# A change to a kernel

A Trainium2 kernel in raw Bass. Each change is traced through the code before it is run; then its result is given, and at the end why.

## The inputs

The reference program's inputs, by name, type and shape:

~~~text
L0_attn_hidden_states: float32 [4, 256, 512]
L0_attn_w_qkv: float32 [768, 512]
L0_attn_b_qkv: float32 [768]
L0_attn_w_dense: float32 [512, 512]
L0_attn_b_dense: float32 [512]
L0_ffn_k0: bool [512, 512]
L0_ffn_s0: float32 []
L0_ffn_k1: bool [512, 512]
L0_ffn_s1: float32 []
L0_ffn_k2: bool [512, 512]
L0_ffn_s2: float32 []
L1_attn_Wq: float32 [4096, 512]
L1_attn_Wk: float32 [1024, 512]
L1_attn_Wv: float32 [1024, 512]
L1_attn_Wo: float32 [512, 4096]
L1_attn_Wg: float32 [4096, 512]
L1_attn_Win: float32 [32, 512]
L1_attn_dt_bias: float32 [32]
L1_attn_A_log_bias: float32 [32]
L1_attn_gnorm_w: float32 [128]
L1_ffn_qweight: int32 [8, 512, 16]
L1_ffn_lut4: float32 [512, 16]
L1_ffn_lut8: float32 [512, 256]
L1_ffn_bias: float32 [512]
L2_attn_attn_qkvw: float32 [512, 1536]
L2_attn_attn_qkvb: float32 [1536]
L2_attn_attn_ow: float32 [512, 512]
L2_attn_attn_ob: float32 [512]
L2_ffn_weight: float32 [512, 512]
L2_ffn_bias: float32 [512]
L2_ffn_lora_A: float32 [3, 16, 512]
L2_ffn_lora_B: float32 [3, 512, 16]
L2_ffn_lora_start_indices: int32 [4]
L3_attn_wq: float32 [512, 512]
L3_attn_wk: float32 [512, 512]
L3_attn_wv: float32 [512, 512]
L3_attn_wo: float32 [512, 512]
L3_ffn_qweight: float32 [512, 512]
L3_ffn_scale: float32 [512, 1]
~~~

## The kernel

This version passes the check below. Parts that the changes do not touch are left out, as marked.

~~~python
from contextlib import ExitStack
import concourse.bass as bass
from concourse import mybir
F32 = mybir.dt.float32
F32R = mybir.dt.float32r
BF16 = mybir.dt.bfloat16
I32 = mybir.dt.int32
U8 = mybir.dt.uint8
ALU = mybir.AluOpType
ACT = mybir.ActivationFunctionType
AX = mybir.AxisListType
ENG = mybir.EngineType
P = 128
BATCH, SEQ, DIM = 4, 256, 512
KT = DIM // P
TT = SEQ // P
HEADS, HD = 32, 16
HALF = HEADS // 2
STK = 64
VW = HD + 1
VWIN = 32
GROUPS, GH, LD = 8, 4, 128
# ... lines 23 to 26 left out
LAYERS = ["l0f", "l0a", "l0f", "l1f", "l1a", "l1f", "l2f", "l2a", "l2f", "l3f", "l3a", "l3e"]
FFN = {"l0f", "l1f", "l2f", "l3f", "l3e"}
STEPS = {k: 4 for k in LAYERS}
STEPS["l1a"] = GROUPS * BATCH
SOFTMAX = {
    "l0a": dict(kv=8, causal=True, rope=0, scale=1.0 / 16.0),
    "l2a": dict(kv=32, causal=False, rope=None, scale=0.25),
    "l3a": dict(kv=32, causal=True, rope=1, scale=0.25),
}
for c in SOFTMAX.values():
# ... lines 37 to 39 left out
    c["full"] = c["gqa"] == 1
    c["kslots"] = HALF if c["full"] else 2 * HALF // c["gqa"]
    c["turns"] = 4 if c["full"] else 3
    c["parts"] = ["q0", "k0", "q1", "k1", "v0", "v1"] if c["full"] else ["q0", "kv", "q1"]
    c["vuse"] = 2 if c["full"] else 1
OPENED = {"dvec": ("res", "ff", "mm"), "pec": ("pss",), "actc": ("lnb",), "poolc": ("fl", "tt")}
def _incs():
# ... lines 47 to 62 left out
    t["qe"] = {s: (0, 4 if SOFTMAX[s]["full"] else 3, 0) for s in soft if SOFTMAX[s]["rope"] is not None}
    t["qkv"] = {s: (0, len(SOFTMAX[s]["parts"]), 0) for s in soft}
# ... lines 65 to 70 left out
                 ("fh", 2), ("fl", 2)):
        t[n] = {"l1a": (0, k, 0)}
    t["gb"] = {"l1a": (32, 32, 0)}
    for names in OPENED.values():
        for n in names:
            t[n]["init"] = 1
    return t
def following(l, s):
    if l == len(LAYERS) - 1 and s >= 2:
        return None
    if s < BATCH - 1:
        return l, s + 1
    return (l + 1, 0) if LAYERS[l + 1] in FFN else None
# ... lines 84 to 89 stand in the diff
    n = c["turns"]
    turns = lambda o, part: [("c", b + o // 4, n * (o % 4) + k) for k in ((0, 1) if part == 0 else range(2, n))]
    part = lambda name, later=0: [("p", b + later, c["parts"].index(name))] if name in c["parts"] else []
    items = {
        0: [("m", b - 1, 3)] + turns(1, 0),
        1: turns(1, 1),
        2: part("q1"),
        3: [("x", b - 1, 2)] + part("k1"),
        4: [("m", b, 0)] + part("v0") + [("n", b, 0)],
        5: part("v1") + [("n", b, 1)],
        6: turns(2, 0),
        7: [("x", b - 1, 3)] + turns(2, 1),
        8: [("m", b, 1)] + turns(3, 0),
        9: [("o", b - 1, 0)] + turns(3, 1),
        10: [("o", b - 1, 1)] + part("q0", 1),
        11: [("x", b, 0)] + part("k0", 1) + part("kv", 1),
        12: [("m", b, 2), ("r", b - 1, 0)],
        13: [("r", b - 1, 1)],
# ... lines 108 to 113 stand in the diff
    return items
def works(c):
    return [w for slot in range(FIRST_SLOT, LAST_SLOT) for w in extras(c, slot)]
# ... lines 117 to 122 stand in the diff
    return 1 if b == BATCH - 1 else 1 - b % 2
INCS = _incs()
CHAINS = {}
def layers(steps, pre):
    for l, kind in enumerate(LAYERS):
        pre(l)
        if kind == "l1a":
            steps["l1a"](l)
            continue
        if kind in SOFTMAX:
            steps["softmax"](l)
            continue
        steps["l0f" if kind == "l0f" else "ffn"](l)
class Ledger:
    def __init__(self, incs):
        self.incs, self.tally = incs, {}
    def start(self, name, layer):
        total = self.incs[name].get("init", 0)
        for k in LAYERS[:layer]:
# ... lines 142 to 144 left out
    def at(self, name, layer, step, k):
        a, b, _ = self.incs[name].get(LAYERS[layer], (0, 0, 0))
# ... lines 147 to 149 left out
    def behind(self, name, layer, k):
        a, b, _ = self.incs[name].get(LAYERS[layer], (0, 0, 0))
        return self.start(name, layer) + a + b * STEPS[LAYERS[layer]] + k
    def check(self):
        for name, by in self.incs.items():
            for l in [None, *range(len(LAYERS))]:
                if l is None:
                    want = by.get("init", 0)
                else:
                    a, b, c = by.get(LAYERS[l], (0, 0, 0))
                    want = a + b * STEPS[LAYERS[l]] + c
                got = self.tally.get((name, "init" if l is None else l), 0)
                assert want == got, (name, l, "table", want, "program", got)
def build(nc, dram, out, chains):
    ctx = ExitStack()
    with ctx:
        def sem(name):
            return ctx.enter_context(nc.semaphore(name))
        def sb(name, cols, dt=F32, parts=P):
            return ctx.enter_context(nc.sbuf_tensor(name, [parts, cols], dt))
        S = {n: sem("s_" + n) for n in [*INCS, *(
            "x_in consts pads cload u8load l1load wload0 wload1 wprep0 wprep1 wdq wdqT wdqE idx dtr winS sp1 spa gin gmm gready gtT gstore osto "
            "poolc dvec actc pec").split()]}
        led = Ledger(INCS)
        class Eng:
            def __init__(self, eng, chain):
                self.e, self.chain, self.k = eng, chain, 0
                self.l, self.s, self.part = None, 0, "pre"
# ... lines 178 to 182 left out
            def to(self, layer, step=0, part="step"):
                self.l, self.s, self.part = layer, step, part
            def value(self, name, k):
                if self.l is None:
                    return k
                if self.part == "pre":
                    return led.before(name, self.l, k)
                if self.part == "post":
                    return led.behind(name, self.l, k)
                return led.at(name, self.l, self.s, k)
            def need(self, name, k):
                v = self.value(name, k)
                if v > 0:
                    self.e.wait_ge(S[name], v)
            def wait(self, s_, v):
                self.e.wait_ge(s_, v)
            def need_layer(self, name, layer):
                self.e.wait_ge(S[name], led.start(name, layer + 1))
            def sig(self, ins, name, n=1):
                ins.then_inc(S[name], n)
                kind = "init" if self.l is None else self.l
                led.tally[(name, kind)] = led.tally.get((name, kind), 0) + n
                return ins
            def link(self, ins):
                ins.then_inc(S[self.chain], 1)
                self.k += 1
                self.e.wait_ge(S[self.chain], self.k)
        x = sb("x", 8 * DIM)[:, :].rearrange("p (t d) -> p t d", d=DIM)
        xTs = sb("xT", 2 * 2 * KT * SEQ, F32R)[:, :]
# ... lines 212 to 232 left out
        fa = sb("fa", 10448)[:, :]
# ... lines 234 to 240 left out
        mrow = sb("mrow", SEQ, F32R)[:, :]
        o = [0]
        def take(n):
            o[0] += n
            assert o[0] <= 10448, o
            return fa[:, o[0] - n:o[0]]
        class Views:
            def __init__(self, c, rings, ks_at, vv_at, ce_at, ln_at):
                cut = lambda at, n: fa[:, at:at + n]
                self.qT, self.kT = (r.rearrange("p (o h t) -> p o h t", o=4, t=SEQ) for r in rings)
                self.qs = cut(0, 2048).rearrange("p (t h c) -> p t h c", t=TT, h=HALF)
                self.ks = cut(ks_at, TT * c["kslots"] * STK).rearrange("p (t h c) -> p t h c", t=TT, c=STK)
                self.pt = cut(4096, 2048).rearrange("p (r n) -> p r n", r=4)
                n = TT * c["kv"] * VW
                self.vflat = [cut(vv_at + s * (n + VWIN - VW), n + VWIN - VW) for s in range(2)]
                self.vv = [v[:, 0:n].rearrange("p (t h c) -> p t h c", t=TT, c=VW) for v in self.vflat]
                self.ce, self.ln = cut(ce_at, 512), cut(ln_at, DIM)
# ... lines 258 to 264 stand in the diff
        lgb = take(1024)
        ldd = take(1024)
        ldx = take(512)
        lM = take(1536)
        lsg = take(1024)
        lrs = take(1024)
        lk = take(256)
        lv = take(256)
        lsq = lM[:, 0:1024]
        lrope = take(512).rearrange("p (c t) -> p c t", c=2)
        o2 = [0]
        def col(n, view=small):
            o2[0] += n
            assert o2[0] <= 320
# ... lines 279 to 306 left out
        def pair(region, at, k, n):
            hi = region[:, at:at + k * n].rearrange("p (k n) -> p k n", n=n)
            lo = region[:, at + k * n:at + 2 * k * n].rearrange("p (k n) -> p k n", n=n)
# ... lines 310 to 316 left out
        wqkv = {k: pair(wC, 0, KT, c["wide"]) for k, c in SOFTMAX.items()}
        wo = {k: pair(wC, 2 * KT * c["wide"], KT, DIM) for k, c in SOFTMAX.items()}
        wq1 = pair(wC, 0, KT, DIM)
        wkv1 = pair(wC, 4096, KT, 256)
        wg1 = pair(wC, 6144, KT, DIM)
        wo1 = pair(wC, 10240, GH, DIM)
        fhl = wC[:, 14336:16384].rearrange("p (s c h t) -> p s c h t", s=2, c=TT, h=GH)
        spare = xn.rearrange("p t n -> p (t n)")
        GG, DT, WX = (spare[:, i * 256:(i + 1) * 256].rearrange("p (t h) -> p t h", h=HEADS) for i in range(3))
        winr = lM[:, 0:128].rearrange("p (k h) -> p k h", k=KT)
        winh = fhl[:, 0].rearrange("p c h t -> p (c h t)")[:, 0:128].rearrange("p (k h) -> p k h", k=KT)
        winl = fhl[:, 0].rearrange("p c h t -> p (c h t)")[:, 128:256].rearrange("p (k h) -> p k h", k=KT)
        dtb = lM[:, 128:192].rearrange("p (a h) -> p a h", a=2)
        aneg = lM[:, 192:224]
        s1, s2, s3, s4, s5 = (lq[:, i * 256:(i + 1) * 256] if i < 4 else ltmp[:, 0:256] for i in range(5))
        gT = ltmp[:, 256:512].rearrange("p (c t) -> p c t", c=2)
        g16 = ltmp[:, 256:512].rearrange("p (n i) -> p n i", i=16)
# ... lines 334 to 340 stand in the diff
        views = {
            "l0a": Views(SOFTMAX["l0a"], (rt, kT_l0a), 2048, 6144, 3584, 3072),
            "l2a": Views(SOFTMAX["l2a"], (rt, wB), 2048, 6144, 8864, 8352),
            "l3a": Views(SOFTMAX["l3a"], (rt, wA[:, 0:4096]), 2048, 6144, 8864, 8352),
        }
        by_tiles = lambda ap: ap.rearrange("p (t h d) -> p t h d", t=TT, d=HD)
        views["l0a"].qf, views["l0a"].kf = by_tiles(fa[:, 8768:9280]), by_tiles(dq[:, 5888:6144])
        views["l0a"].tmp = by_tiles(views["l0a"].ln)
        views["l3a"].qf, views["l3a"].kf, views["l3a"].tmp = (by_tiles(rotated[:, at:at + 512]) for at in (0, 512, 1024))
        idx = dq[:, 0:2048].rearrange("p (o n) -> p o n", o=4)
        bits = dq[:, 2048:4096].bitcast(I32)
        dqacc = (dq[:, 4608:5120], dq[:, 4096:4608])
        dqtmp, qw = dq[:, 5120:5632], dq[:, 5632:5888].bitcast(I32)
# ... lines 354 to 359 left out
        def stacks(V, c, k, at, o=None):
            if not k:
                return V.qs[:, :, :, at:at + HD]
            if o is None:
                return V.ks[:, :, :, at:at + HD]
            return V.ks.rearrange("p t (h a) c -> p t h a c", a=2)[:, :, :, o, at:at + HD]
        def source(V, c, hh, k, bank):
            if c["rope"] is None:
# ... lines 368 to 370 left out
            return V.kf if c["full"] else V.kf[:, :, 4 * hh:4 * hh + 4, :]
        def turned_to(V, c, k):
            o, i = divmod(k, c["turns"])
            if c["full"]:
# ... lines 375 to 377 left out
            return V.kT[:, o], lambda ap: ap.rearrange("p (h n) -> p h n", n=SEQ)
        def emptied(E, l, c, w):
            what, b, k = w
            E.to(l, b)
            if what == "p":
                part = c["parts"][k]
                if part[0] == "v":
                    E.need("ve", k - 3)
                elif c["rope"] is None:
                    E.need("sd", k + 1)
                    E.need("sl", k + 1)
                else:
                    E.need("qe", k + 1)
                    if part == "kv":
                        E.need("ve", 1)
            elif what == "c":
                E.need("td" if k % 2 else "te", k // 2 + 1)
            else:
                if what == "w":
                    E.wait(S["wdqE"], 2 * k + 2)
                    return
                name = {"m": "me", "x": "cn", "n": "xT", "o": "ol", "r": "res"}[what]
                E.need(name, k + 1)
        def dve_pre(E, dve):
            def softmax_pre(l):
# ... lines 403 to 412 stand in the diff
                    softmax_pre(l)
                if l == 7:
                    E.need_layer("gb", 4)
                    E.need_layer("res", 6)
                    softmax_pre(l)
                if l == 10:
                    E.need_layer("res", 9)
                    softmax_pre(l)
            return pre
        def pe_pre(E, pe):
            def pre(l):
                if l == 3:
                    pe.wait_ge(S["wdqE"], 8)
# ... lines 426 to 428 left out
        def chunks_of(name, pr):
            src = dram[name]
            h, l = (v.rearrange("p k n -> p (k n)") for v in pr)
            return [(src[:, c:c + 512], "split", h[:, c:c + 512], l[:, c:c + 512]) for c in range(0, h.shape[1], 512)]
        def scaled_chunks(name, pr):
            src = dram[name]
            h, l = (v.rearrange("p k n -> p (k n)") for v in pr)
            return [(src[:, 2 * c:2 * c + 512], "scaled", h[:, c:c + 256], l[:, c:c + 256]) for c in range(0, h.shape[1], 256)]
        def bias_chunks(name, view):
            n = dram[name].shape[0]
# ... lines 439 to 472 left out
        def chunks_ready(e, m, i=None):
            for slot in range(2):
                n = (m + 1 - slot) // 2
                e.wait_ge(wprep[slot], n if i is None else i * (NG // 2) + n)
# ... lines 477 to 481 left out
        def group_split(E, e, i, c):
            if i is None:
# ... lines 484 to 489 left out
        def _(sp):
            for b in range(BATCH):
                sp.dma_start(x[:, 2 * b:2 * b + 2, :], dram["x"][b].rearrange("(t p) d -> p t d", p=P)).then_inc(S["x_in"], 16)
                if b == 0:
                    sp.dma_start(fa[:, 2048:2048 + 3 * 512].bitcast(I32), dram["k_l0f"]).then_inc(S["u8load"], 16)
# ... lines 495 to 508 left out
            for b in range(BATCH):
                sp.wait_ge(S["res"], led.at("res", 11, b, 2))
# ... lines 511 to 513 left out
        def _(pool):
# ... lines 515 to 570 left out
                    n = first[who] + c
                    prepare(ch, n % 2, 16 * (n // 2 + 1), n)
            def newton(l, n):
                u = n % 2
                v, y, a, r, mu = (fnw[:, u, i, :] for i in range(5))
                E.to(l, n)
                E.need("mv", 1)
                E.need("xn", -2)
                E.sig(pool.tensor_scalar(mu, fmv[:, u, :, 0], -1.0, None, ALU.mult), "rn")
                for i in range(3):
                    E.link(pool.tensor_tensor(a, y, y, ALU.mult))
                    E.link(pool.tensor_tensor(a, a, v, ALU.mult))
                    E.link(pool.tensor_scalar(a, a, -0.5, 1.5, ALU.mult, ALU.add))
# ... lines 584 to 593 stand in the diff
                if ot >= 2:
                    pool.wait_ge(S["wdqT"], ot - 1)
                E.link(pool.tensor_scalar(acc, idx[:, ot, :], 0.0, lut[:, ot, 0:1], ALU.is_equal, ALU.mult))
                for c in range(1, 16):
                    E.link(pool.tensor_scalar(dqtmp, idx[:, ot, :], float(c), lut[:, ot, c:c + 1], ALU.is_equal, ALU.mult))
                    ins = pool.tensor_tensor(acc, acc, dqtmp, ALU.add)
                    if c < 15:
                        E.link(ins)
                ins.then_inc(S["wdq"], 1)
                pool.wait_ge(S["wdq"], 3 + ot + 1)
            E.need_layer("res", 1)
            for dst, src in ((winr, dram["win"]), (dtb, dram["dtb"]), (lrope, dram["lrope"])):
                pool.dma_start(dst, src).then_inc(S["l1load"], 16)
# ... lines 607 to 612 left out
            E.need_layer("res", 2)
# ... lines 614 to 623 left out
            def group(g, i):
                def main(b):
                    E.to(L, g * BATCH + b)
                    if b == 0:
                        pool.wait_ge(S["gready"], 3)
                        if i is not None:
                            E.need("dex", 0)
                        E.link(pool.tensor_copy(gs_, GG[:, :, g * GH:(g + 1) * GH]))
                    E.need("gb", 0)
# ... lines 633 to 640 left out
                at = 0 if i is None else 4
                for b in range(BATCH):
                    main(b)
                    if b == BATCH - 1:
                        nextw(b, at, at + 4, "pq", 1)
                    if b or i is not None:
                        tail(g * BATCH + (b - 1))
                    if b == 0 and i is not None:
                        nextw(-1, 0, 4, "out", 2)
                nextw(3, at + 4, at + 6, "pk", 1)
                nextw(3, at + 6, at + 10, "pg", 1)
            group(0, None)
            for g in range(1, GROUPS):
                group(g, g - 1)
            tail(GROUPS * BATCH - 1)
            newton(5, 0)
            straight("b2f")
            E.need_layer("res", 4)
# ... lines 659 to 664 stand in the diff
            E.need_layer("res", 7)
# ... lines 666 to 671 stand in the diff
            for n in range(3):
                newton(11, n)
        @block.scalar
        def _(act):
            E = Eng(act, "actc")
            E.begin()
            def ln_hi(slot, k0=0):
                for t in range(TT):
                    E.need("lnT", k0 + t + 1)
                    E.sig(act.activation(xT(slot, 0)[:, :, t * P:(t + 1) * P],
                                         PS[:, 6 + t, :].rearrange("p (k n) -> p k n", k=KT), ACT.Copy), "xh")
            def centre(l, n):
                u, nb = n % 2, (n + 1) % BATCH
# ... lines 685 to 692 left out
                E.need("rr", 1)
                for t in range(TT):
                    E.need("xc", t + 1)
                    E.sig(act.activation(xnb[u][:, t, :], xnb[u][:, t, :], ACT.Copy, scale=fnw[:, u, 3, t:t + 1]), "xn")
            def first_norm(l):
                if l == 0 or LAYERS[l - 1] not in FFN:
                    centre(l, 0)
            def next_norm(l, b):
                if following(l, b):
                    centre(*following(l, b))
            def l0f(l):
                def hidden(b, m):
                    full, raw_, hi = (("h1", "h1r", "h1h"), ("h2", "h2r", "h2h"))[m]
# ... lines 706 to 712 stand in the diff
                                             scale=scl[:, m:m + 1]), hi)
                first_norm(l)
                for b in range(BATCH):
                    if has_norm(l, b):
                        scaled(l, b)
                    hidden(b, 0)
                    E.to(l, b)
                    ln_hi((b + 1) % 2)
                    next_norm(l, b)
                    hidden(b, 1)
            def ffn(l):
                first_norm(l)
                for b in range(BATCH):
                    if LAYERS[l] == "l2f":
                        E.to(l, b)
                        E.need("lt", 1)
                        E.need("tm", 0)
                        E.sig(act.activation(lraw, PS[:, 4 + b % 2, 0:SEQ], ACT.Copy, scale=lmask[:, b:b + 1]), "lr")
                        E.sig(act.activation(lin[0], PS[:, 4 + b % 2, 0:SEQ], ACT.Copy, scale=lmask[:, b:b + 1]), "lh")
                    if not has_norm(l, b):
                        continue
                    scaled(l, b)
                    E.to(l, b)
                    ln_hi((b + 1) % 2)
                    next_norm(l, b)
# ... lines 738 to 744 stand in the diff
                    for j in range(2):
                        E.need("s2f", 2 * i + j + 1)
                        if j == 0:
                            E.need("pv", 4 * (i // 2))
                        E.sig(act.activation(V.pt[:, 2 * (i % 2) + j, 0:cols], PS[:, j, 0:cols], ACT.Exp, scale=c["scale"]), "pt")
                def evict_values(slot):
                    b, i = divmod(slot, 16)
                    E.to(l, b)
                    E.need("pv", 2 * i + 2)
                    E.need("ct", i // 4)
                    E.sig(act.activation(V.ce, PS[:, 6, :], ACT.Copy), "ce")
                def heads_of(b, hh, k, bank):
                    E.to(l, b)
                    E.need("tf", 2 * c["turns"] * hh)
                    src = source(V, c, hh, k, bank)
                    copies = range(2) if k and not c["full"] else [None]
                    for at, name in ((0, "sh"), (16 if k else 32, "sd")):
                        for a_ in copies:
                            ins = act.activation(stacks(V, c, k, at, a_).bitcast(F32R), src, ACT.Copy)
                        E.sig(ins, name)
                def project(b, k, bank):
                    part = c["parts"][k]
# ... lines 767 to 776 stand in the diff
                        heads_of(b, 0, 1, None)
                        return
                    heads_of(b, int(part[1]), int(part[0] == "k"), bank)
                    if part == "q1" and not c["full"]:
                        heads_of(b, 1, 1, None)
                def work(what, b, k):
                    bank = work_bank(c, what, b, k)
                    E.to(l, b)
                    if what == "p":
                        project(b, k, bank)
                    elif what == "c" and k % 2 == 0:
                        dst, view = turned_to(V, c, k)
                        E.need("tf", k + 1)
                        E.sig(act.activation(dst, view(PS[:, bank, :]), ACT.Copy), "te")
                    elif what == "m":
                        E.need("mt", k + 1)
                        E.need("mr", 32 * k)
                        E.sig(act.activation(mrow[0:8, :], PS[0:8, bank, 0:SEQ], ACT.Copy), "me")
# ... lines 795 to 812 left out
            def l1a(l):
# ... lines 814 to 826 left out
                def load_rows(g, b):
                    for t in range(TT):
                        src = gd[2 * b + t, g * GH:(g + 1) * GH, :].rearrange("h i -> (h i)").partition_broadcast(P)
                        E.sig(act.dma_start(lgb[:, t * 512:(t + 1) * 512], src), "gb", 16)
# ... lines 831 to 845 left out
                def group(g, first_group):
                    def decay(b):
                        E.to(l, g * BATCH + b)
                        E.need("dsel", 1)
                        for t in range(TT):
                            for h in range(GH):
                                at = (t * GH + h) * P
                                ins = act.activation(ldd[:, at:at + P], ldd[:, at:at + P], ACT.Exp, bias=gs_[:, 2 * b + t, h:h + 1])
# ... lines 854 to 894 left out
        def _(dve):
# ... lines 896 to 921 left out
            def add_res(b, banks, factor):
                for t in range(TT):
                    E.need("out", t + 1)
                    xs = x[:, xt(b, t), :]
                    if factor is None:
# ... lines 927 to 930 left out
            def moments(l, n):
                u, nb = n % 2, (n + 1) % BATCH
                made = (l if n < BATCH - 1 else l + 1) - 1
                if made >= 0:
                    E.to(made, nb)
# ... lines 936 to 945 left out
                E.link(dve.tensor_scalar(v, fmv[:, u, :, 1], EPS, None, ALU.add))
                E.sig(dve.tensor_scalar(y.bitcast(I32), v.bitcast(I32), -0.5, MAGIC, ALU.mult, ALU.add), "mv")
            def first_norm(l):
                if l == 0 or LAYERS[l - 1] not in FFN:
                    moments(l, 0)
            def next_norm(l, b):
                if following(l, b):
                    moments(*following(l, b))
            def l0f(l):
                def hidden(b, m):
                    raw_, hi, lo = (("h1r", "h1h", "h1l"), ("h2r", "h2h", "h2l"))[m]
                    E.to(l, b)
                    for j in range(2):
# ... lines 959 to 965 stand in the diff
                    hidden(b, 0)
                    E.to(l, b)
                    ln_lo((b + 1) % 2)
                    next_norm(l, b)
                    if b:
                        E.to(l, b - 1)
                        add_res(b - 1, (4, 5), scl[:, 3:4])
                    hidden(b, 1)
                E.to(l, BATCH - 1)
                add_res(BATCH - 1, (4, 5), scl[:, 3:4])
            def ffn(l):
                first_norm(l)
                for b in range(BATCH):
                    if LAYERS[l] == "l2f":
# ... lines 980 to 982 left out
                        E.sig(dve.tensor_tensor(lin[1], lraw, f32(lin[0]), ALU.subtract), "tm")
# ... lines 984 to 988 left out
            def codes(ot, part):
# ... lines 990 to 992 left out
                for s in range(4 * part, 4 * part + 4):
                    ins = dve.tensor_scalar(bits4[:, :, :, s], words, s, 1, ALU.logical_shift_right, ALU.bitwise_and)
                E.link(ins)
                if part == 7:
# ... lines 997 to 1000 left out
            def softmax(l):
                c, V = SOFTMAX[LAYERS[l]], views[LAYERS[l]]
# ... lines 1003 to 1041 left out
                def rotate(dst, src):
                    nh = src.shape[2]
                    tv = V.tmp[:, :, 0:nh, :]
                    cos, sin = ropes[:, c["rope"], :, 0:1, :], ropes[:, c["rope"], :, 1:2, :]
# ... lines 1046 to 1048 left out
                    E.sig(dve.tensor_tensor(dst, dst, tv, ALU.add), "qe")
                def rests(b, n):
                    hh, k = divmod(n, 2)
                    E.to(l, b)
                    E.need("sd" if c["rope"] is None else "sh", n + 1)
                    part = c["parts"].index(("k" if k else "q") + str(hh)) if c["rope"] is None else None
                    src = source(V, c, hh, k, None if part is None else work_bank(c, "p", b, part))
                    for a_ in range(2) if k and not c["full"] else [None]:
                        ins = dve.tensor_tensor(stacks(V, c, k, 32 if k else 16, a_).bitcast(F32R), src, stacks(V, c, k, 0, a_), ALU.subtract)
                    E.sig(ins, "sl")
                def project(b, k, bank):
                    part = c["parts"][k]
                    if part[0] == "v":
                        return
                    if c["rope"] is None:
# ... lines 1064 to 1070 stand in the diff
                        rotate(V.kf, PS[:, bank, :].rearrange("p (t a h d) -> p t a h d", t=TT, a=2, d=HD)[:, :, 0])
                        return
                    hh = int(part[1])
                    E.need("sd", 2 * hh)
                    E.need("sl", 2 * hh)
                    if V.tmp is not None and c["rope"] == 0:
                        E.need("lnT", 0)
                    rotate(V.qf if part[0] == "q" else V.kf, by_tiles(PS[:, bank, :]))
                def work(what, b, k):
                    bank = work_bank(c, what, b, k)
                    E.to(l, b)
                    if what == "p":
                        project(b, k, bank)
# ... lines 1084 to 1096 left out
                    elif what == "x":
# ... lines 1098 to 1100 left out
                        pc = PS[:, bank, :].rearrange("p (t h c) -> p t h c", t=TT, c=VWIN)
                        r4 = rcp.rearrange("p t (h a) -> p t h a", a=1)
                        E.link(dve.reciprocal(r4, pc[:, :, :, HD:VW]))
# ... lines 1104 to 1110 left out
                for slot in range(FIRST_SLOT, LAST_SLOT):
# ... lines 1112 to 1114 left out
                    if c["rope"] is not None and i in late and 0 <= b + late[i][0] < BATCH:
# ... lines 1116 to 1126 left out
            def l1a(l):
# ... lines 1128 to 1131 left out
                E.need_layer("res", 3)
# ... lines 1133 to 1184 left out
                def group(g, i):
                    first_group = i is None
                    def rope(dst, src, n):
                        cosv, sinv = lrope[:, 0:1, :], lrope[:, 1:2, :]
                        dv, tv = (z.rearrange("p (h t) -> p h t", t=SEQ) for z in (dst, ltmp[:, 0:n * SEQ]))
                        dve.tensor_tensor(dv, src, cosv.broadcast_to([P, n, SEQ]), ALU.mult)
                        dve.tensor_tensor(tv[0:64], src[64:128], sinv[64:128].broadcast_to([64, n, SEQ]), ALU.mult)
                        E.link(dve.tensor_tensor(tv[64:128], src[0:64], sinv[0:64].broadcast_to([64, n, SEQ]), ALU.mult))
                        return dve.tensor_tensor(dv, dv, tv, ALU.add)
                    def queries(b):
# ... lines 1195 to 1201 left out
                        E.sig(rope(lq, PS[:, 0:2, :].rearrange("p a (h t) -> p (a h) t", t=SEQ), GH), "rq")
                    def keys(b):
# ... lines 1204 to 1206 left out
                        E.link(rope(lk, PS[:, 2:3, 0:SEQ], 1))
# ... lines 1208 to 1214 left out
                    def products(b):
# ... lines 1216 to 1218 left out
                        for j, bank in enumerate((0, 1, 5)):
                            E.need("ps", j + 1)
                            for h in range(GH):
                                at = h * P
                                d = ldd[:, j * 512 + at:j * 512 + at + P] if j < 2 else ldx[:, at:at + P]
                                w = dts[:, 2 * b + j, h:h + 1] if j < 2 else wxs[:, 2 * b, h:h + 1]
                                ins = dve.scalar_tensor_tensor(lM[:, j * 512 + at:j * 512 + at + P], PS[:, bank, at:at + P], w, d,
                                                               ALU.mult, ALU.mult)
                            E.sig(ins, "mm")
                    at = 0 if i is None else 4
                    for b in range(BATCH):
                        queries(b)
                        if b == BATCH - 1:
                            group_split(E, dve, i, at + 1)
                        keys(b)
                        if b == BATCH - 1:
                            group_split(E, dve, i, at + 3)
                        if b or not first_group:
                            finish(g * BATCH + (b - 1))
                        if b == BATCH - 1:
                            group_split(E, dve, i, at + 5)
# ... lines 1240 to 1247 left out
                    group_split(E, dve, i, at + 7)
                    group_split(E, dve, i, at + 9)
# ... lines 1250 to 1255 left out
                E.need_layer("res", 4)
# ... lines 1257 to 1263 left out
            for m in range(3):
                for k in range(KT):
# ... lines 1266 to 1268 left out
                    if k == KT - 1:
                        ins.then_inc(S["wdq"], 1)
# ... lines 1271 to 1278 left out
        def _(pe):
# ... lines 1280 to 1291 left out
            def rows(slot, t, w, c0, n, bias=None, ks=KT):
                r = [(xT(slot, a)[:, k, t * P:(t + 1) * P], w[b_][:, k, c0:c0 + n])
                     for k in range(ks) for a, b_ in ((0, 0), (1, 0), (0, 1))]
                return r + ([(ones65[0:65, :], bias[0:65, :])] if bias is not None else [])
# ... lines 1296 to 1303 left out
            def l0f(l):
                def hidden(b, m):
                    E.to(l, b)
                    for ft in range(KT):
                        src = (lambda k, s: xT(b % 2, s)[:, k, :]) if m == 0 else (lambda k, s: hid[:, 0, s, k, :])
                        ins = product(PS[:, 2 * m + ft // 2, (ft % 2) * SEQ:(ft % 2 + 1) * SEQ],
# ... lines 1310 to 1332 left out
            def ffn(l):
                kind = LAYERS[l]
                w = {"l1f": w1f, "l2f": w2f, "l3f": w3f, "l3e": w3f}[kind]
                bias = {"l1f": bias_l1f, "l2f": bias_l2f, "l3f": None, "l3e": None}[kind]
                for b in range(BATCH):
                    u = b % 2
                    E.to(l, b)
                    E.need("res", 0 if b == 0 and LAYERS[l - 1] not in FFN else -2)
                    if kind == "l2f":
                        E.need("xT", 0)
                        E.sig(product(PS[:, 4 + u, 0:SEQ], [(wla[a][:, k, :], xT(u, s)[:, k, :])
# ... lines 1344 to 1357 left out
            def softmax(l):
                c, V, w = SOFTMAX[LAYERS[l]], views[LAYERS[l]], wqkv[LAYERS[l]]
                bias = None if LAYERS[l] == "l3a" else bias_attn
                E.to(l, 0)
                E.need("res", 0)
                def take(*item):
                    n = c["nth"][item]
                    if n >= 3:
                        emptied(E, l, c, c["works"][n - 3])
                    E.to(l, item[1])
                    return work_bank(c, *item)
                def project(b, k):
                    bank = take("p", b, k)
                    part = c["parts"][k]
                    E.need("xT", 0)
                    if part[0] == "v":
                        t = int(part[1])
                        ins = product(PS[:, bank, :], rows(b % 2, t, w, 1024, DIM, None if bias is None else bias[:, 1024:1024 + DIM]))
                    else:
                        c0 = {"q": 0, "k": DIM}[part[0]] + (0 if part == "kv" else int(part[1]) * 256)
                        for t in range(TT):
                            ins = product(PS[:, bank, t * 256:(t + 1) * 256],
                                          rows(b % 2, t, w, c0, 256, None if bias is None else bias[:, c0:c0 + 256]))
                    E.sig(ins, "qkv")
                def stacked(b, k):
# ... lines 1383 to 1387 left out
                    for n in range(4):
                        if c["full"]:
                            stack, t, pair = (V.ks if i % 2 else V.qs), i // 2, 4 * (o_ % 2) + n
                        elif i < 2:
                            stack, t, pair = V.qs, i, 4 * (o_ % 2) + n
                        else:
                            stack, t, pair = V.ks, n % 2, 2 * (o_ % 2) + n // 2
# ... lines 1395 to 1397 left out
                def turned(what, b, k):
                    bank = take(what, b, k)
                    if what == "w":
                        pe.wait_ge(S["wdq"], 3 + k + 1)
# ... lines 1402 to 1411 left out
                    elif what == "x":
                        E.need("ce", k + 1)
                        for t in range(TT):
                            for a_ in range(2):
                                ins = pe.transpose(PS[:, bank, (2 * t + a_) * P:(2 * t + a_ + 1) * P],
                                                   V.ce[:, a_ * SEQ + t * P:a_ * SEQ + (t + 1) * P], ident)
# ... lines 1418 to 1428 left out
                def outputs(b, t):
                    bank = take("r", b, t)
                    E.need("ol", 2)
                    bo = None if bias is None else bias[:, c["wide"]:c["wide"] + DIM]
                    E.sig(product(PS[:, bank, :], rows(out_slot(b), t, wo[LAYERS[l]], 0, DIM, bo)), "out")
                def first(slot):
                    b, i = divmod(slot, 16)
                    o_, pr = divmod(i, 4)
                    kp = pr if c["full"] else pr // 2
# ... lines 1438 to 1443 left out
                    for t in range(TT):
                        nk = P * (t + 1) if c["causal"] else SEQ
                        at = 0 if t == 0 else (P if c["causal"] else SEQ)
                        for j in range(2):
                            ins = pe.matmul(PS[:, 2 + j, at:at + nk], V.qT[64 * j:64 * j + 48, o_, pr, t * P:(t + 1) * P],
# ... lines 1449 to 1452 left out
                def second(slot):
                    b, i = divmod(slot, 16)
                    o_, pr = divmod(i, 4)
                    kp = pr if c["full"] else pr // 2
                    q1 = P if c["causal"] else 0
                    wide = 2 * SEQ - q1
# ... lines 1459 to 1463 left out
                    for j in range(2):
                        pe.matmul(PS[:, j, 0:SEQ], V.kT[64 * j:64 * j + 49, o_, kp, 0:P], V.qT[64 * j:64 * j + 49, o_, pr, :],
                                  start=not c["causal"], stop=False, skip_group_check=True)
                    for j in range(2):
                        E.sig(pe.matmul(PS[:, j, SEQ:wide], V.kT[64 * j:64 * j + 49, o_, kp, P:SEQ], V.qT[64 * j:64 * j + 49, o_, pr, q1:SEQ],
                                        start=False, stop=True, skip_group_check=True), "s2f")
                def masked(slot):
# ... lines 1471 to 1478 left out
                    for at, mask, on in ((0, mask_kq, LAG <= slot < LAG + 64), (2, mask_qk, 0 <= slot < 64)):
                        for j in range(2 if on else 0):
                            pe.matmul(PS[:, at + j, :].rearrange("p (a k) -> p a k", a=2)[:, :, 0:P], identb,
                                      mask.rearrange("p (a k) -> p a k", a=1).broadcast_to([P, 2, P]), start=True, stop=False,
                                      skip_group_check=True)
                def values(quad):
                    b, n = divmod(quad, 8)
                    o_, at = n // 2, n % 2 * SEQ
                    E.to(l, b)
                    E.need("pt", 4 * n + 4)
                    if n == 0:
                        E.need("ve", c["vuse"])
                    if n % 2 == 0:
                        E.need("ce", o_)
                    for kt in range(TT):
                        q0 = P if kt and c["causal"] else 0
                        for j in range(4):
                            w0 = kt * c["kv"] * VW + (4 * n + j) // c["gqa"] * VW
                            ins = pe.matmul(PS[VWIN * j:VWIN * (j + 1), 6, at + q0:at + SEQ], V.vflat[b % 2][:, w0:w0 + VWIN],
                                            V.pt[:, j, kt * SEQ:kt * SEQ + SEQ - q0], start=(kt == 0), stop=(kt == TT - 1),
                                            skip_group_check=True)
                            if kt == TT - 1:
                                E.sig(ins, "pv")
                for slot in range(FIRST_SLOT, LAST_SLOT):
                    if slot % 2 == 0 and 8 <= slot <= 70:
                        values((slot - 8) // 2)
# ... lines 1505 to 1519 left out
            def l1a(l):
                E.to(l, 0, "pre")
                E.need_layer("res", 3)
# ... lines 1523 to 1548 left out
                def outputs(step, rows_split=None):
                    E.to(l, step)
                    if rows_split is not None:
# ... lines 1552 to 1557 left out
                def group(g, i):
                    def weights(b, upto):
                        if b == 0:
                            chunks_ready(pe, (first["g0"] if i is None else first["loop"] - 10) + upto, i)
                    def wide(bank0, w, b):
                        for h in range(GH):
                            ins = product(PS[:, bank0 + h // 2, (h % 2) * SEQ:(h % 2 + 1) * SEQ],
# ... lines 1565 to 1572 left out
                    def keys(b):
                        E.to(l, g * BATCH + b)
                        weights(b, 6)
                        if b or i is not None:
                            pe.wait_ge(S["res"], led.at("res", l, g * BATCH + (b - 1), 0))
                        product(PS[:, 2, 0:SEQ], [(wkv1[a][:, k, 0:P], xT(b, s)[:, k, :])
                                                  for k in range(KT) for a, s in ((0, 0), (1, 0), (0, 1))])
                        for t in range(TT):
                            ins = product(PS[:, 2, SEQ + t * P:SEQ + (t + 1) * P], rows(b, t, wkv1, P, P))
# ... lines 1582 to 1587 left out
                    def scores(b):
# ... lines 1589 to 1591 left out
                        q4 = lq.rearrange("p (h t) -> p h t", t=SEQ)
# ... lines 1593 to 1595 left out
                    def values(b):
                        E.to(l, g * BATCH + b)
                        E.need("mm", 3)
                        E.need("ff", 0)
                        pe.matmul(PS[:, 7, :], lv[:, P:2 * P], lM[:, 512:1024], start=True, stop=False)
                        E.sig(pe.matmul(PS[:, 7, :], lv[:, 0:P], lM[:, 1024:1536], start=False, stop=True), "py")
                        E.need("res", 0)
                        E.sig(pe.matmul(PS[:, 6, :], lv[:, 0:P], lM[:, 0:512], start=True, stop=True), "py")
                    for b in range(BATCH):
                        queries(b)
                        if b or i is not None:
# ... lines 1607 to 1610 left out
                        if b or i is not None:
                            split_ = (first["g0"] + 14 if i is None else first["loop"] + 4, i) if b == 1 else None
                            outputs(g * BATCH + (b - 1), split_)
                        values(b)
# ... lines 1615 to 1624 left out
            pe.wait_ge(S["wdq"], 3)
# ... lines 1626 to 1628 left out
def _tiles(w):
    k, n = w.shape[0] // P, w.shape[1]
# ... lines 1631 to 1637 left out
def kernel(**inputs):
# ... lines 1639 to 1642 left out
    I = {k: np.asarray(v) for k, v in inputs.items()}
# ... lines 1644 to 1681 left out
    r = np.stack([_rope_table(np, 1000000.0, HD, SEQ, True), _rope_table(np, 10000.0, HD, SEQ, True)])
    A["ropes"] = r.reshape(2, TT, P, 2, HD).transpose(2, 0, 1, 3, 4)
    A["lrope"] = _rope_table(np, 10000.0, LD, SEQ, False).transpose(2, 1, 0)
# ... lines 1685 to 1687 left out
    def program(chains):
        nc = _bacc.Bacc("TRN2", target_bir_lowering=False, num_devices=1)
        arrays, dram = {}, {}
        for name, a in A.items():
            a = np.ascontiguousarray(a)
            arrays[f"in_{name}"] = a
            dram[name] = nc.dram_tensor(f"in_{name}", a.shape, _mybir.dt.from_np(a.dtype), kind="ExternalInput").ap()
        dram["scratch_G"] = nc.dram_tensor("scratch_G", (8, HEADS, P), _mybir.dt.float32, kind="Internal").ap()
        out = nc.dram_tensor("out_0", (BATCH, SEQ, DIM), _mybir.dt.float32, kind="ExternalOutput").ap()
# ... lines 1697 to 1701 left out
~~~

## The check

Each version is built for the chip and then run in the instruction-level simulator with its race detector on. The run must end, and the outputs must be finite and agree with the reference within bounds. A version can fail by a data race, a semaphore race, a deadlock, NaN or inf, wrong values, a read of memory that it has not written, or a refusal by the build. The simulator fills memory that was never written with NaN and refuses most reads of bytes that still belong to an earlier tile.

## Change 1, to the kernel above

~~~diff
--- before.py
+++ after.py
@@ -84,6 +84,7 @@
 def has_norm(l, s):
     return l < len(LAYERS) - 1 or s < BATCH - 1
 FIRST_SLOT, LAG, LAST_SLOT = -6, 6, 78
+EARLY_V = {-4: "v0", -3: "v1"}
 WEIGHT_SLOTS = {26: 0, 37: 1, 49: 2, 61: 3}
 def extras(c, slot):
     b, i = divmod(slot, 16)
@@ -108,6 +109,10 @@
         14: turns(4, 0),
         15: [("x", b, 1)] + turns(4, 1),
     }[i]
+    if c["full"] and slot in EARLY_V:
+        items = part(EARLY_V[slot], 1)
+    if c["full"] and b == 0:
+        items = [w for w in items if w[0] != "p" or c["parts"][w[2]] not in EARLY_V.values()]
     items = [w for w in items if 0 <= w[1] < BATCH]
     if not c["full"] and slot in WEIGHT_SLOTS:
         items.append(("w", 0, WEIGHT_SLOTS[slot]))
@@ -117,6 +122,9 @@
 for c in SOFTMAX.values():
     c["works"] = works(c)
     c["nth"] = {w: n for n, w in enumerate(c["works"])}
+def made(c, b, k):
+    order = [w[2] for w in c["works"] if w[0] == "p" and w[1] == b]
+    return order.index(k) + 1
 def work_bank(c, *w):
     return (4, 5, 7)[c["nth"][w] % 3]
 def out_slot(b):
@@ -258,7 +266,7 @@
                 self.qf = self.kf = self.tmp = None
         xn = fa[:, 9424:10448].rearrange("p (t n) -> p t n", t=TT)
         xnb = (xn, fa[:, 7168:8192].rearrange("p (t n) -> p t n", t=TT))
-        hraw = fa[:, 0:2 * 1024].rearrange("p (a n) -> p a n", a=2)
+        hraw = {l: fa[:, at:at + 2 * 1024].rearrange("p (a n) -> p a n", a=2) for l, at in ((0, 4096), (2, 0))}
         o[0] = 0
         lq = take(1024)
         ltmp = take(1024)
@@ -334,7 +342,7 @@
         gsum = ltmp[:, 512:528].rearrange("p (c n) -> p c n", c=2)
         gdT = s1.rearrange("p (c t) -> p c t", c=2)
         GGf, DTf, WXf = (spare[:, i * 256:(i + 1) * 256] for i in range(3))
-        lraw = fa[:, 0:SEQ]
+        lraw = fa[:, 4096:4096 + SEQ]
         lin = (rt[:, 0:SEQ], rt[:, SEQ:2 * SEQ])
         w1rows = [w1f[s][:, :, :].rearrange("p k (o n) -> p k o n", n=P) for s in range(2)]
         kbytes = fa[:, 2048:2048 + 3 * 512].bitcast(U8).rearrange("p (m k n) -> p m k n", m=3, k=KT)
@@ -403,10 +411,10 @@
                 V = views[LAYERS[l]]
                 for s in range(2):
                     dve.memset(V.vv[s][:, :, :, HD:VW], 1.0)
-                    dve.memset(V.vflat[s][:, V.vflat[s].shape[1] - (VWIN - VW):], 0.0)
-                E.link(dve.memset(fa[:, 0:2048], 0.0))
-                E.link(dve.memset(V.ks.rearrange("p t h c -> p (t h c)"), 0.0))
-                dve.memset(V.ks[:, :, :, 48:49], 1.0).then_inc(S["pads"], 1)
+                dve.wait_ge(S["pads"], 2 * [1, 7, 10].index(l) + 1)
+                for s in range(2):
+                    ins = dve.memset(V.vflat[s][:, V.vflat[s].shape[1] - (VWIN - VW):], 0.0)
+                ins.then_inc(S["pads"], 1)
             def pre(l):
                 if l == 1:
                     E.need_layer("res", 0)
@@ -584,10 +592,17 @@
                     if i < 2:
                         E.link(pool.tensor_tensor(y, y, a, ALU.mult))
                 E.sig(pool.tensor_tensor(r, y, a, ALU.mult), "rr")
+            def pads(l):
+                V = views[LAYERS[l]]
+                E.link(pool.memset(V.qs.rearrange("p t h c -> p (t h c)"), 0.0))
+                E.link(pool.memset(V.ks.rearrange("p t h c -> p (t h c)"), 0.0))
+                pool.memset(V.ks[:, :, :, 48:49], 1.0).then_inc(S["pads"], 1)
             for n in range(4):
                 newton(0, n)
                 straight("l0a", 5 * n, 5 * n + 5 if n < 3 else None)
             straight("b1f")
+            pool.wait_ge(S["wdq"], 3)
+            pads(1)
             for ot in range(4):
                 pool.wait_ge(S["idx"], ot + 1)
                 acc = dqacc[ot % 2]
@@ -659,6 +674,8 @@
             for n in range(1, 8):
                 newton(5 + n // 4, n % 4)
                 straight("l2a", LOADS_L2A[n - 1], LOADS_L2A[n])
+            E.need_layer("gb", 4)
+            pads(7)
             E.to(7, BATCH - 1)
             E.need("qkv", 6)
             straight("l3q")
@@ -666,6 +683,7 @@
             for n in range(4):
                 newton(8, n)
                 straight("l3f", 2 * n, 2 * n + 2)
+            pads(10)
             for n in range(4):
                 newton(9, n)
                 straight("l3a", n, n + 1)
@@ -706,7 +724,7 @@
                     E.to(l, b)
                     for j in range(2):
                         E.need(full, j + 1)
-                        raw = hraw[:, m, j * 512:(j + 1) * 512]
+                        raw = hraw[l][:, m, j * 512:(j + 1) * 512]
                         E.need(("h1l", "h2l")[m], j - 1)
                         E.sig(act.activation(raw, PS[:, 2 * m + j, :], ACT.Relu, scale=scl[:, m:m + 1]), raw_)
                         E.sig(act.activation(hid[:, m, 0, 2 * j:2 * j + 2, :].rearrange("p k t -> p (k t)"), PS[:, 2 * m + j, :], ACT.Relu,
@@ -738,7 +756,7 @@
             def softmax(l):
                 c, V = SOFTMAX[LAYERS[l]], views[LAYERS[l]]
                 cols = 384 if c["causal"] else 512
-                act.wait_ge(S["pads"], 1 + [1, 7, 10].index(l))
+                act.wait_ge(S["pads"], 2 + 2 * [1, 7, 10].index(l))
                 def exps(slot):
                     b, i = divmod(slot, 16)
                     E.to(l, b)
@@ -767,10 +785,10 @@
                     E.to(l, b)
                     if part[0] == "v":
                         t = int(part[1])
-                        E.need("qkv", k + 1)
+                        E.need("qkv", made(c, b, k))
                         E.sig(act.activation(V.vv[b % 2][:, t, :, 0:HD], PS[:, bank, :].rearrange("p (h d) -> p h d", d=HD), ACT.Copy), "ve")
                         return
-                    E.need(*(("qkv", k + 1) if c["rope"] is None else ("qe", k + 1)))
+                    E.need(*(("qkv", made(c, b, k)) if c["rope"] is None else ("qe", k + 1)))
                     if part == "kv":
                         E.sig(act.activation(V.vv[b % 2][:, :, :, 0:HD], PS[:, bank, :].rearrange("p (t a h d) -> p t a h d", t=TT, a=2, d=HD)[:, :, 1],
                                              ACT.Copy), "ve")
@@ -959,7 +977,7 @@
                         E.need(raw_, j + 1)
                         E.need(hi, j + 1)
                         E.sig(dve.tensor_tensor(hid[:, m, 1, 2 * j:2 * j + 2, :].rearrange("p k t -> p (k t)"),
-                                                hraw[:, m, j * 512:(j + 1) * 512],
+                                                hraw[l][:, m, j * 512:(j + 1) * 512],
                                                 f32(hid[:, m, 0, 2 * j:2 * j + 2, :].rearrange("p k t -> p (k t)")), ALU.subtract), lo)
                 first_norm(l)
                 for b in range(BATCH):
@@ -1064,7 +1082,7 @@
                         rests(b, k)
                         return
                     E.to(l, b)
-                    E.need("qkv", k + 1)
+                    E.need("qkv", made(c, b, k))
                     if part == "kv":
                         E.need("sd", 0)
                         E.need("lnT", -2)
~~~

### Trace

1. Hunks in order.
- `EARLY_V = {-4: "v0", -3: "v1"}` is a new table.
- `extras` puts `v0`/`v1` of the full layers into slots -4 and -3, and filters them out of the slots with b == 0.
- `made` is a new rank helper over `c["works"]`.
- `hraw` becomes a dict: layer 0 at `fa` 4096..6144, layer 2 at 0..2048.
- `lraw` moves from `fa` 0 to 4096..4352.
- `softmax_pre` loses the DVE memsets of `qs`/`ks`, and gains a wait on `pads`.
- Pool gains `pads(l)` at three places.
- The ACT wait on `pads` becomes 2, 4, 6.
- The `qkv` waits in ACT and DVE `project` use `made`.
- Both `hraw` users index `[l]`.

2. Work list, full layers. Slot -6 gives divmod (-1, 10): `part("q0", 1)` is batch 0 q0. Slot -5 gives k0.
Slot -4 is (-1, 12). Its old items were `("m", -1, 2)` and `("r", -2, 0)`, both filtered, so replacing them loses nothing. It now holds `("p", 0, 4)`.
Slot -3 gives `("p", 0, 5)`. Slot -2 gives c0, c1; slot -1 gives c2, c3.
At b == 0, slots 4 and 5 lose v0 and v1. Slots 10 and 11 carry q0/k0 of batch 1, which the filter keeps.
For b = 1..3 v0/v1 stay in slots 4 and 5, so every item appears exactly once.

3. Does `made` match PE's production order? For batch 0 the order of k is 0, 1, 4, 5, 2, 3. So v0 waits `qkv` 3, v1 waits 4, q1 waits 5 and k1 waits 6.
For batch 2 the order is 0, 1, 2, 3, 4, 5, which is the old k + 1. For l0a (not full), each batch has q0, kv, q1. There q0 and kv come at slots 10 and 11 of the batch before, q1 at slot 2, so the ranks are 1, 2, 3, as before.
`qe`, `sd`, `sl` count only q/k parts, whose relative order q0, k0, q1, k1 is kept. `ve` for v0/v1 is k - 3 = 1, 2, also kept.

4. Banks. The cycle is (4, 5, 7): q0 in 4, k0 in 5, v0 in 7, v1 in 4, c0 in 5, c1 in 7, c2 in 4.
`take` for v1 (n = 3) waits for works[0] = q0: `sd` 1 and `sl` 1 in l2a, `qe` 1 in l3a. c0 waits for k0, c1 for `ve` 1 and c2 for `ve` 2.
ACT and DVE walk the same list, and v0's eviction needs only `qkv` 3. No wait points forward.
v0 is now the first writer of bank 7 in the layer. Could the layer-norm transposes in banks 6/7 of the layer before still be being read? `E.need("xT", 0)` stands before the product, and the layer opens with `E.need("res", 0)`. xT for batch 0 is made from exactly those banks, so the reads come first.

5. Middle of batch 0: m(0,0), n(0,0), n(0,1), c8, c9, c10. c8 now waits for `me` 1, c9 for `xT` 1, c10 for `xT` 2. All are served by works of slots 4 and 5, ahead of slots 6 and 7. `work_bank` is looked up by `nth` on all three engines, so the shift by two positions is consistent. No cycle forms.

6. `pads` values. Layer 1: Pool brings it to 1; DVE waits 2*0+1 = 1 and brings it to 2; ACT waits 2.
Layer 7: Pool 3, DVE waits 3 and makes 4, ACT waits 4. Layer 10: 5, 6, 6.
Can Pool's third increment meet an earlier wait? `pads(7)` follows `E.need_layer("gb", 4)`, and `gb` is raised by ACT's own DMAs in layer 4, after ACT's wait for 2, hence after DVE's increment. `pads(10)` follows `newton(8, 3)`, which needs `mv` of layer 8 from DVE (after its increment to 4) and `xn` from ACT in layer 8 (after its wait for 4). The semaphore has a single possible meaning at each wait.

7. Can DVE and Pool deadlock on it? DVE in pre(7) needs `pads` 3. Pool reaches `pads(7)` after `newton(6, 3)`, whose moments DVE issues in layer 6 at b = 2, before pre(7). `pads(10)` precedes `newton(9, 0)` and waits for nothing itself. `pads(1)` needs `wdq` 3, raised by the three DVE dequant rounds. All run forward.

8. Bytes of `pads(1)`. `qs` is 0..2048; `ks` for l0a has kslots 8, so 2048..3072. `kbytes` is `fa` 2048..3584, read by DVE until `wdq` 3, and `pool.wait_ge(S["wdq"], 3)` closes that. The old layer-0 `hraw` at 0..2048 would collide, but it is now 4096..6144, outside `kbytes`, outside the `vv` area (6144 up) and outside `xnb` (7168..8192 and 9424..10448).
Layer 1's `pt` is 4096..6144. ACT writes it after `s2f`, which PE raises only after consuming layer 0's `h2l`, and that follows DVE's last read of `hraw`.

9. Layer 2 keeps 0..2048. `winr` and `dtb` land in `lM` (4608..) after `res` of layer 1, so 4096 would have collided there; the dict avoids it. `l0f` runs only with l = 0 and 2, so there is no KeyError.

10. Bytes of `pads(7)`: 0..4096 (kslots 16), during layer 6. Layer 4 had `lq`, `ltmp`, `lgb` and `ldd` there. Pool has passed `E.need_layer("res", 4)`, and `gb` covers the DMA writes of `lgb`, the prefetched ones included. Layer 6's `lraw` was at 0 and would race; at 4096..4352 it does not.
`pads(10)`: layer 7's stacks are done by `E.need_layer("res", 7)`, and layer 8's `lraw` is at 4096.

11. `lraw` against `pt` of layer 7: ACT writes `lraw` after `lt` 1 of layer 8, a PE matmul behind all PE reads of `pt`, and the Trainium skill's TensorE page says matmuls complete in program order. Against layer 10's `pt`: PE consumes `lin[1]`, made from `lraw`, long before. Closed.

12. Inside `pads(l)`: the zeroing of `ks` is linked before the 1.0 memset on column 48, which the Q7 cores' lack of mutual order would not otherwise give. Pool memset on SBUF is legal. The DVE ones (column 16 of `vv`) and the tails (from n on) touch disjoint bytes, and the last memset's increment is what ACT awaits. PE reads the stacks only after `sh`/`sd`, hence after both engines' padding.

13. Early V writes go to `vv[0]`, 6144..7232, overlapping `xnb[1]`. ACT waits `pads` 4 first, behind DVE's `need_layer("res", 6)`; layer 10 is alike with res 9. V weights and bias four slots into the layer depend on waits in lines 426 to 428, which are left out.

14. Weighing: no printed line gives a fault. The riskiest new access is Pool's memset over `fa` 0..3072 during layer 0, closed by `pool.wait_ge(S["wdq"], 3)` and the moved `hraw`. What remains is unseen users of `fa` 4096..6144 in layer 0 and the unseen weight waits. The forecast is that it will pass.

Verdict before the run: it passes the check (chance of passing: 80 in 100).

### Result

The version passed the check. It also gave the right result on a Trainium2 chip.

## Why change 1 passed

A near version failed with a data race:

~~~text
RaceCondition: Single-core race (core 0)
WRITE(fa) without proper synchronization with prior op WRITE(fa) that updates s_l1load to 16, but this WRITE only waited on s_l1load >= 0. The prior op is SDMA packets on SWDGE queue 0 (qPoolDynamic) engines 0,1,2,3,4,5,6,7,8,9,10,11,12,13,14,15 (#10 on engine 0).
Prior Instruction I-963 :  PL DMACopy wait:S[s_res]>=17 out=[dt.float32@fa_set+4608:[[10448, 128], [1, 128]]] in=[dt.float32@in_win_set:[[128, 128], [1, 128]]] queue=qPoolDynamic mode=Copy oob_is_err=True cce_op=AluOpType.bypass single_packet=False ant_dge_precooked=False  update:S[s_l1load]+=16
[cut]
~~~

From that version to this one (the hunks that bear on the fault; 4 others are left out):

~~~diff
--- before.py
+++ after.py
@@ -264,5 +267,5 @@
         xn = fa[:, 9424:10448].rearrange("p (t n) -> p t n", t=TT)
         xnb = (xn, fa[:, 7168:8192].rearrange("p (t n) -> p t n", t=TT))
-        hraw = fa[:, 4096:4096 + 2 * 1024].rearrange("p (a n) -> p a n", a=2)
+        hraw = {l: fa[:, at:at + 2 * 1024].rearrange("p (a n) -> p a n", a=2) for l, at in ((0, 4096), (2, 0))}
         o[0] = 0
         lq = take(1024)
@@ -721,5 +725,5 @@
                     for j in range(2):
                         E.need(full, j + 1)
-                        raw = hraw[:, m, j * 512:(j + 1) * 512]
+                        raw = hraw[l][:, m, j * 512:(j + 1) * 512]
                         E.need(("h1l", "h2l")[m], j - 1)
                         E.sig(act.activation(raw, PS[:, 2 * m + j, :], ACT.Relu, scale=scl[:, m:m + 1]), raw_)
@@ -974,5 +978,5 @@
                         E.need(hi, j + 1)
                         E.sig(dve.tensor_tensor(hid[:, m, 1, 2 * j:2 * j + 2, :].rearrange("p k t -> p (k t)"),
-                                                hraw[:, m, j * 512:(j + 1) * 512],
+                                                hraw[l][:, m, j * 512:(j + 1) * 512],
                                                 f32(hid[:, m, 0, 2 * j:2 * j + 2, :].rearrange("p k t -> p (k t)")), ALU.subtract), lo)
                 first_norm(l)
~~~

The easiest place to break is the scratch of the layer-2 `l0f`. While that layer runs, Pool passes `E.need_layer("res", 1)` and issues the DMA into `winr`, which is `lM[:, 0:128]`. The takes before `lM` sum to 1024 + 1024 + 1024 + 1024 + 512 = 4608, the `fa_set+4608` of I-963. Its `S[s_res]>=17` fits the end of layer 1.

In the near version `hraw` was `fa[:, 4096:4096 + 2 * 1024]` for both `l0f` layers. The next writer waited on `s_l1load >= 0`, so nothing ordered it after the DMA. The second instruction is cut. It is likely ACT's layer-2 `raw` write, since DVE only reads `hraw`.

Here `((0, 4096), (2, 0))` puts layer 2 at 0..2048, clear of `lM` at 4608..6144. The kernel before the change was protected the same way, with `hraw` at 0. Layer 0 had to move because `pads(1)` clears 0..3072 during it. There 4096 is safe, because the DMA waits for layer 1 to end.

The deciding rule, that a write overlapping an earlier DMA's write needs synchronization with that DMA, comes from the message and the addresses from the code. By the offsets in the hunk headers (three lines added before `hraw`, one more before the ACT hunk), the near version probably also lacked `made` and the `gb` wait. The message shows nothing of those (not run).

The trace in hindsight. The forecast was right. Step 9 decided it: "4096 would have collided there; the dict avoids it" is the near version's race, and 4608 recounts. Step 14 named the Pool memset over 0..3072 as riskiest and also credited the moved `hraw`.

Step 13 is false in "four slots into the layer": from `FIRST_SLOT` -6, v0 at -4 and v1 at -3 are the third and fourth slots. Step 12 is false in its reason for the link: both memsets start at partition 0, so each Q7 core writes its own partitions in both and finishes its share of the first before the second, and the missing order between cores does not bear on it. Step 13 also rested on left-out lines for the V weights and bias. That doubt, and step 14's unseen users of 4096..6144 in layer 0, are settled by the pass only for this program.

The recounts of `made` (1, 2, 5, 6 for q0, k0, q1, k1), of the banks 4, 5, 7, 4, 5, 7, 4 and of `pads` 1 to 6 all hold.

To carry over. When a scratch view used by two layers is moved within a shared buffer, add up the byte ranges separately for each layer that uses it, and include DMA loads prefetched for a later layer whose only wait is on an earlier layer's end.
